# A change to a kernel

A Trainium2 kernel in raw Bass. Each change is traced through the code before it is run; then its result is given, and at the end why.

## The inputs

The reference program's inputs, by name, type and shape:

~~~text
L0_attn_x: float32 [1, 2048, 512]
L0_attn_w_qkv: float32 [512, 1536]
L0_attn_w_out: float32 [512, 512]
L0_attn_q_gain: float32 [16]
L0_ffn_gate_w: float32 [512, 8]
L0_ffn_w_gate: float32 [8, 512, 352]
L0_ffn_w_up: float32 [8, 512, 352]
L0_ffn_w_down: float32 [8, 352, 512]
L0_ffn_sw_gate: float32 [512, 704]
L0_ffn_sw_up: float32 [512, 704]
L0_ffn_sw_down: float32 [704, 512]
~~~

## The kernel

This version passes the check below. Parts that the changes do not touch are left out, as marked.

~~~python
from contextlib import ExitStack
import numpy as np
import concourse.bass as bass
import concourse.mybir as mybir
F32 = mybir.dt.float32
F32R = mybir.dt.float32r
BF16 = mybir.dt.bfloat16
I32 = mybir.dt.int32
U32 = mybir.dt.uint32
ALU = mybir.AluOpType
ACT = mybir.ActivationFunctionType
AX = mybir.AxisListType.X
P = 128
T, D = 2048, 512
NT, KC = T // P, D // P
HEADS, HD = 16, 32
HG = 4
NG = HEADS // HG
CH = 512
NC, TPC = T // CH, CH // P
E, TOPK, FH, FS = 8, 2, 352, 704
MAX_TILES = TOPK * T // P + E - 1
# ... lines 23 to 26 left out
STEP_AT = [0, 4, 12, 24, 40]
# ... lines 28 to 87 left out
def build(nc, x, w_qkv, w_out, q_gain, gate_w, w_gate, w_up, w_down, sw_gate, sw_up, sw_down,
          rope_cos, rope_sin, numbers, out):
    with ExitStack() as ctx:
        def sem(name):
            return ctx.enter_context(nc.semaphore(name))
        BASE = -(-nc.sbuf_base // 32) * 32
        TOP = 229344
        def at(name, offset, shape, dt):
            size = int(np.prod(shape[1:])) * (2 if dt == BF16 else 4)
            assert BASE + offset + size <= TOP, (name, offset, size)
            return nc.alloc_sbuf_tensor_at(name, shape, dt, offset=BASE + offset)
# ... lines 99 to 106 left out
        x_early = at("x_early", 135168, [P, EARLY, D], F32)
        x_late = at("x_late", 167936, [P, NT - EARLY, D], F32)
# ... lines 109 to 135 left out
        scores = ctx.enter_context(nc.psum_tensor("scores", [P, 2, 2, CH], F32))
        bank = [ctx.enter_context(nc.psum_tensor(f"bank{n}", [P, CH], F32)) for n in range(4)]
        y_ps, sums_ps, qkv_ps, turn_ps = bank
# ... lines 139 to 161 left out
        x1 = at("x1", 65536, [P, NT, D], F32)
        x_res = at("x_res", 193536, [P, 4, D], F32)
        rows = at("rows", 106496, [P, 4, D], F32)
        y_raw = at("y_raw", 114688, [P, 4, NG, P], F32)
        wo_l = at("wo_l", 122880, [P, NG, D], F32R)
# ... lines 167 to 169 left out
        wo_raw = at("wo_raw", 176128, [P, NG, D], F32)
        wo_h = at("wo_h", 185344, [P, NG, D], F32R)
# ... lines 172 to 174 left out
        x_first = [at(f"x_first{n}", 16384 + 8192 * (n // 2) + 4096 + 2048 * (n % 2), [P, D], F32) for n in range(TPC)]
        GATE, UP, DOWN = 0, 2 * KC * FH, 4 * KC * FH
        SLOT = 4 * KC * FH + 6 * D
        FIRST_H, SECOND_H = 2 * P + P // 2, 3 * P
        MIXED = P // 2
        GATE_0, UP_0, MIX_0, DOWN_0 = 0, 4 * KC * P, 8 * KC * P, 10 * KC * P
        GATE_1, UP_1, DOWN_1 = 0, 2 * KC * SECOND_H, 4 * KC * SECOND_H
        ffn_w = at("ffn_w", 98304, [P, 2, SLOT], F32R)
        spill = at("spill", 203776, [P, D], F32R)
        raw = at("raw", 167936, [P, SLOT // 2], F32)
        silu = at("silu", 185344, [P, 2, CH], F32)
        hid_h = at("hid_h", 189440, [P, 3, CH], F32R)
        hid_l = at("hid_l", 195584, [P, 3, CH], F32R)
        stage = at("stage", 201728, [P, 2, D], F32)
# ... lines 189 to 212 left out
        x_tile = [at("x_tile0", 201728, [P, D], F32), at("x_tile1", 199424, [P, D], F32)]
        x_second = at("x_second", 203776, [P, D], F32)
# ... lines 215 to 222 left out
        y_tile = at("y_tile", 189440, [P, 2, D], F32)
        extra = at("extra", 133120, [P, 4, TOPK, D], F32)
# ... lines 225 to 243 left out
        xs_dram = nc.dram_tensor("x_sorted", [MAX_TILES * P, D], F32, kind="Internal").ap()
        ys_dram = nc.dram_tensor("y_sorted", [MAX_TILES * P, D], F32, kind="Internal").ap()
        half_dram = nc.dram_tensor("first_half", [T, D], F32, kind="Internal").ap()
# ... lines 247 to 256 left out
        ffn_loaded = [sem(f"ffn_loaded{n}") for n in range(3)]
        ffn_high, ffn_low = sem("ffn_high"), sem("ffn_low")
        gated, silu_done, product_done = sem("gated"), sem("silu_done"), sem("product_done")
        hid_high, hid_low, down_done, down_read = sem("hid_high"), sem("hid_low"), sem("down_done"), sem("down_read")
# ... lines 261 to 277 left out
        out_rows = out.rearrange("b s d -> (b s) d")
        z_ps = [scores[:, n // 2, n % 2] for n in range(4)]
        x1T_ps = [bank[0][:], bank[1][:]]
        def y_of(t):
            return y_raw[:, t % 4] if t >= TPC else y_first[t][:]
        def x_of(t):
            n = (t - TPC) % 8
            if t < TPC:
                return x_first[t][:]
            return rows[:, n] if n < 4 else x_res[:, n - 4]
        logits_ps, counts_ps, part_ps = turn_ps, qkv_ps, qkv_ps
        gate_tile, up_tile, xt_ps, ht_ps, out_tile = scores[:, 0, 0], scores[:, 0, 1], scores[:, 1, 0], scores[:, 1, 1], bank[0]
        LOTS = E + 2
        PIECES = 3
        RAW_AT = [0, KC * FH, 2 * KC * FH]
        def slot_of(lot):
            return (lot + 1) % 2
        def weights_of(lot):
            if 0 < lot < LOTS - 1:
                return w_gate[lot - 1], w_up[lot - 1], w_down[lot - 1]
            half = slice(0, FIRST_H) if lot == 0 else slice(FIRST_H, FS)
            return sw_gate[:, half], sw_up[:, half], sw_down[half, :]
        def raw_at(lot, piece):
            return (0, SECOND_H * KC, RAW_AT[2])[piece] if lot == LOTS - 1 else RAW_AT[piece]
        def areas_of(lot, piece):
            slot, start = slot_of(lot), raw_at(lot, piece)
            if lot == 0 and piece < 2:
                rows_ = raw[:, start:start + KC * FIRST_H].rearrange("p (k n) -> p k n", k=KC)
                full = [ffn_w[:, slot, f:f + 2 * KC * P].rearrange("p (k n) -> p k n", k=KC)
                        for f in ((GATE_0, UP_0)[piece] + low * 2 * KC * P for low in range(2))]
                mixed = [ffn_w[:, slot, f:f + KC * P].rearrange("p (k n) -> p k n", k=KC)[:, :, MIXED * piece:MIXED * (piece + 1)]
                         for f in (MIX_0 + low * KC * P for low in range(2))]
# ... lines 310 to 316 stand in the diff
            if lot == LOTS - 1:
                return [(raw[:, start:start + 2 * D], [ffn_w[:, slot, DOWN_1 + low * 3 * D:DOWN_1 + low * 3 * D + 2 * D] for low in range(2)]),
                        (raw[:, start + 2 * D:start + 3 * D], [ffn_w[:, slot, DOWN_1 + 2 * D:DOWN_1 + 3 * D], spill[:]])]
            first = (GATE, UP, DOWN)[piece]
            n = KC * FH if piece < 2 else 3 * D
            r, full = FH - 2 * P, 2 * D
            if piece < 2:
                cuts = [(P, 0, n)]
            else:
                cuts = [(P, 0, full), (r, full, n)]
            return [(raw[0:p, start + a:start + b],
                     [ffn_w[0:p, slot, first + low * n + a:first + low * n + b] for low in range(2)]) for p, a, b in cuts]
        def shared_chunks(half):
            return [(0, P), (0, P), (MIXED, P)] if half == 0 else [(0, P)] * 3
        def stationary(half, slot, which, low, k, hc):
            if half == 0 and hc == 2:
                first = MIX_0 + (low * KC + k) * P
            elif half == 0:
                first = (GATE_0, UP_0)[which] + (low * KC + k) * 2 * P + hc * P
            else:
# ... lines 337 to 347 stand in the diff
            sp.dma_start(x_of(t), x_rows[t * P:(t + 1) * P, :]).then_inc(x_row_loaded[t % 8], 16)
        def load_piece(sp, lot, piece):
            if lot == 1:
                sp.wait_ge(lot0_low, piece + 1)
            if 1 < lot < LOTS - 1:
                sp.wait_ge(ffn_low, PIECES * (lot - 2) + piece + 1)
            if lot == LOTS - 1:
                sp.wait_ge(ffn_low, PIECES * (lot - 2) + (2, 3, 5)[piece])
            src, start = weights_of(lot)[piece], raw_at(lot, piece)
            to, n = raw[:, start:], src.shape[1]
            if piece < 2:
# ... lines 359 to 366 stand in the diff
            sp.wait_ge(y_ready, NC * NG)
            for t in range(TPC, 2 * TPC):
                load_x_row(sp, t)
            for t in range(2 * TPC, NT):
                if t >= TPC + 8:
                    sp.wait_ge(x1_ready, t - 7)
                load_x_row(sp, t)
                if t == 2 * TPC:
                    sp.wait_ge(sums_done, len(ADDING) * NG)
                    sp.wait_ge(wo_low, NG + 1)
                    for piece in range(PIECES):
                        load_piece(sp, 0, piece)
                sp.wait_ge(y_low, t - 3)
                sp.wait_ge(y_high, t - 3)
                load_y(sp, t)
            for piece in range(2):
                load_piece(sp, 1, piece)
            def store_half(t):
                sp.wait_ge(down_read, t + 1)
                sp.dma_start(half_dram[t * P:(t + 1) * P, :], stage[:, t % 2]).then_inc(half_stored[t % 2], 16)
            for t in range(TPC):
                store_half(t)
            for t in range(TPC, 2 * TPC):
                store_half(t)
            sp.wait_ge(router_steps, R_STEPS)
            load_piece(sp, 1, 2)
            wait_scattered(sp, SCATTER_ORDER[-1])
            for piece in range(PIECES):
                load_piece(sp, 2, piece)
            for n in range(2):
                sp.wait_ge(half_stored[n], 16 * STASHED // 2)
            sp.wait_ge(xs_first_loaded[1], 16)
# ... lines 399 to 402 left out
            for lot in range(3, LOTS):
                for piece in range(PIECES):
                    load_piece(sp, lot, piece)
# ... lines 406 to 412 left out
        def tail_tensor(pe):
            pe.wait_ge(wo_high, NG + 1)
            pe.wait_ge(wo_low, NG + 1)
            for t in range(NT):
# ... lines 417 to 420 left out
                for m, (ys, ws) in enumerate(((y_h, wo_h), (y_l, wo_h), (y_h, wo_l))):
                    for g in range(NG):
                        mm = nc.tensor.matmul(z_ps[t % 4], ys[:, t % 2, g, :], ws[:, g, :],
                                              start=(m == 0 and g == 0), stop=(m == 2 and g == NG - 1))
                mm.then_inc(projected, 1)
# ... lines 426 to 453 left out
        def pe_tile(pe, j, half, odd):
# ... lines 455 to 473 left out
            if has_last(j):
# ... lines 475 to 477 left out
                for k, (k0, kn) in enumerate(HC):
                    mm = nc.tensor.transpose(ht_ps[0:kn, k * P:(k + 1) * P], hidden[:, k0:k0 + kn], ident[:])
                mm.then_inc(hid_turned, 1)
            first = isinstance(j, int) and j == 0
            if is_tile(j):
                tile_product(up_tile, slot, UP, j).then_inc(tile_upped, 1)
            if has_next(j) and not first:
# ... lines 485 to 487 left out
        def pe_tile_down(pe, j):
# ... lines 489 to 497 left out
            for m, (hs, low) in enumerate(((ht_h, 0), (ht_l, 0), (ht_h, 1))):
                for k, (k0, kn) in enumerate(HC):
                    mm = nc.tensor.matmul(out_tile[:], hs[0:kn, k, :], moving(slot_before, DOWN + (low * 3 + k) * D, D, kn),
                                          start=(m == 0 and k == 0), stop=(m == 2 and k == 2))
            mm.then_inc(tile_done, 1)
        def xt_of(i):
            return (xt_second_h, xt_second_l) if isinstance(i, int) and i == 1 else (xt_h, xt_l)
        def tile_product(to, slot, first, j):
            high, low_part = xt_of(j)
            for m, (xs, low) in enumerate(((high, 0), (low_part, 0), (high, 1))):
                for k in range(KC):
                    mm = nc.tensor.matmul(to[:, 0:FH], xs[:, k, :], moving(slot, first + (low * KC + k) * FH, FH),
                                          start=(m == 0 and k == 0), stop=(m == 2 and k == KC - 1))
            return mm
        def turn_x_tile(pe, i, half, odd):
# ... lines 513 to 521 left out
            for k in range(KC):
                mm = nc.tensor.transpose(xt_ps[:, k * P:(k + 1) * P], (x_second if second else x_tile[odd])[:, k * P:(k + 1) * P], ident[:])
            mm.then_inc(xs_turned, 1)
        def pe_turn_x1(pe, s):
# ... lines 526 to 528 left out
            for k in range(KC):
                mm = nc.tensor.transpose(x1T_ps[s % 2][:, k * P:(k + 1) * P], x1[:, s, k * P:(k + 1) * P], ident[:])
            mm.then_inc(x1_turned, 1)
        def pe_parts(pe, c):
# ... lines 533 to 536 left out
            for m, xs in enumerate((x1T_h, x1T_l)):
                for k in range(KC):
                    mm = nc.tensor.matmul(part_ps[0:2 * E, :], gw_split[:, k, :], xs[:, k, c * CH:(c + 1) * CH],
                                          start=(m == 0 and k == 0), stop=(m == 1 and k == KC - 1))
            mm.then_inc(part_done, 1)
        def pe_logits(pe, c):
            pe.wait_ge(part_copied, c + 1)
            for tt in range(TPC):
                t = TPC * c + tt
                mm = nc.tensor.transpose(logits_ps[:, 2 * E * t:2 * E * (t + 1)], part[:, c % 2, tt * P:(tt + 1) * P], ident[0:2 * E, 0:2 * E])
            mm.then_inc(logits_done, 1)
# ... lines 548 to 552 left out
        def moving(slot, first, n, rows_=P):
            return ffn_w[0:rows_, bass.ds(slot, 1), first:first + n].rearrange("p a n -> p (a n)")
        def pe_shared(pe, half):
            lot = half * (LOTS - 1)
            slot = slot_of(lot)
            if half == 0:
                pe.wait_ge(lot0_low, PIECES)
            for c in range(NC + 1):
                for hc, (p0, p1) in enumerate(shared_chunks(half)):
                    b = half * NC + c
                    if c < NC:
                        n = b * 3 + hc
                        if n >= 2:
                            pe.wait_ge(product_done, n - 1)
                        for which in range(1 if p0 else 2):
                            if half == 1 and c == 0 and hc == 0:
                                pe.wait_ge(ffn_low, PIECES * (lot - 1) + which + 1)
                            for m, (xs, low) in enumerate(((x1T_h, 0), (x1T_l, 0), (x1T_h, 1))):
                                for k in range(KC):
                                    mm = nc.tensor.matmul(scores[:, which, n % 2, :], stationary(half, slot, which, low, k, hc),
                                                          xs[:, k, c * CH:(c + 1) * CH],
                                                          start=(m == 0 and k == 0), stop=(m == 2 and k == KC - 1))
                            mm.then_inc(gated, 2 if p0 else 1)
                            if half == 0 and n == 2 and which == 0:
                                pe_parts(pe, 3)
                            if half == 1 and c == 0 and hc == 0 and which == 0:
                                pe_tile_down(pe, MAX_TILES)
                        if half == 0 and n == 0:
                            pe_parts(pe, 2)
                        if half == 0 and n < 2:
                            for s in range(NT - TPC + 2 * n, NT - TPC + 2 * n + 2):
                                pe_turn_x1(pe, s)
                        if half == 0 and 1 <= n < 3:
                            pe_logits(pe, n + 1)
                    if half == 1 and hc == 0 and c == 1:
                        pe.wait_ge(tile_copied, MAX_TILES)
                        pe.wait_ge(ffn_low, PIECES * lot)
                    if hc == 0 and 0 < c < NC:
                        for tt in range(TPC):
                            pe_shared_down(pe, half, slot, c - 1, tt, range(3))
                            if half == 0 and NC * (c - 1) + tt == TOTALS_AFTER:
                                pe_totals(pe)
                            if half == 0 and NC * (c - 1) + tt == COUNT_AFTER:
                                pe_count(pe)
                    if hc == 0 and c == NC:
                        for tt in range(2):
                            pe_shared_down(pe, half, slot, c - 1, tt, range(2))
                        for tt in range(2):
                            pe_shared_down(pe, half, slot, c - 1, tt, range(2, 3))
                        if half == 0:
                            turn_x_tile(pe, 0, 0, 0)
                        for tt in range(2, TPC):
                            pe_shared_down(pe, half, slot, c - 1, tt, range(3))
        def pe_shared_down(pe, half, slot, c, tt, parts):
            b = half * NC + c
            n = NC * b + tt
            if parts[0] == 0 and n >= 2:
                pe.wait_ge(down_read, n - 1)
# ... lines 611 to 620 stand in the diff
            pe.wait_ge(router_steps, CHOSEN_STEPS)
            pe.wait_ge(tables_made, 1)
            nc.tensor.matmul(counts_ps[:, TOTALS:TOTALS + P], chosen_b[:].rearrange("p t e -> p (t e)"), ones_b[:],
                             start=True, stop=True).then_inc(totalled, 1)
        def pe_count(pe):
            pe.wait_ge(router_steps, TOTAL_STEPS)
            pe.wait_ge(earlier_made, 1)
            nc.tensor.matmul(counts_ps[:, 0:(NT + 1) * E], totals_b[:], earlier_b[:].rearrange("p t e -> p (t e)"), start=True, stop=False)
            nc.tensor.matmul(counts_ps[:, 0:NT * E], tri_b[:], chosen_b[:].rearrange("p t e -> p (t e)"), start=False, stop=True).then_inc(counted, 1)
        def act_split_y(act, t):
            act.wait_ge(y_loaded[t % 4], 16 * (t // 4 + 1))
            if t == 0:
                act.wait_ge(scores_ready, 2 * SLOTS * NG)
            if t >= 2:
                act.wait_ge(projected, t - 1)
            nc.scalar.copy(y_h[:, t % 2], y_of(t)).then_inc(y_high, 1)
        def tail_scalar(act):
            for t in range(NT + 2):
                if t + 1 < NT:
                    act_split_y(act, t + 1)
                s = t - NORM_LAG
                if 0 <= s < NT - TPC:
# ... lines 643 to 649 stand in the diff
                        last = nc.scalar.copy(high, src)
                    last.then_inc(lot0_high, 1)
                if t >= TURN_LAG:
                    act_x1T(act, t - TURN_LAG)
                if t in PARTS_AT:
                    act_copy_parts(act, PARTS_AT.index(t))
            act_shared(act, 0)
            act_split_x(act, 0, 0)
            each_tile(act, act_tile)
            act_shared(act, 1)
            act.wait_ge(last_steps, TPC + 3)
            for i in range(TPC // 2):
                t = NT - TPC + i
                nc.scalar.activation(x1[:, t], x1[:, t], ACT.Identity, bias=last_over[:, i:i + 1], scale=last_rstd[:, i:i + 1]).then_inc(out_ready, 1)
            act.wait_ge(out_ready, NT - TPC // 2)
            act.dma_start(out_rows[(NT - TPC // 2 - 1) * P:(NT - TPC // 2) * P, :], x1[:, NT - TPC // 2 - 1]).then_inc(out_stored, 16)
        def act_split_x(act, i, odd):
            act.wait_ge(xs_turned, i + 1)
            if not isinstance(i, int) or i > 1:
                act.wait_ge(tile_upped, i)
            elif i:
                act.wait_ge(down_done, NT)
            else:
                act.wait_ge(hid_low, 3 * NC)
            nc.scalar.copy(xt_of(i)[0][:], xt_ps.rearrange("p (k n) -> p k n", k=KC)).then_inc(xt_high, 1)
            if not isinstance(i, int) or i + 2 < MAX_TILES:
                act.dma_start(x_tile[odd][:], xs_dram[bass.ds((i + 2) * P, P), :]).then_inc(xs_loaded[odd], 16)
        def act_tile(act, j, half, odd):
            if is_tile(j):
                act.wait_ge(tile_gated, j + 1)
                if has_last(j):
                    act.wait_ge(tile_hidden, j)
# ... lines 682 to 697 left out
        def act_norm(act, c, src, done, tiles=range(TPC)):
            act.wait_ge(ln_ready, c + 1 if done is x1_ready else NC + c + 1)
            for i in tiles:
                nc.scalar.activation(x1[:, TPC * c + i], src(i), ACT.Identity, bias=mean_over[:, c % 2, i:i + 1], scale=rstd[:, c % 2, i:i + 1]).then_inc(done, 1)
# ... lines 702 to 705 left out
        def act_shared(act, half):
            for c in range(NC):
                b = half * NC + c
                for hc, (p0, p1) in enumerate(shared_chunks(half)):
                    n = b * 3 + hc
                    act.wait_ge(gated, 2 * n + 1)
                    if n >= 2:
                        act.wait_ge(hid_low, n - 1)
# ... lines 714 to 717 left out
                    nc.scalar.activation(silu[p0:p1, n % 2], scores[0:p1 - p0, 0, n % 2, :], ACT.Silu).then_inc(silu_done, 1)
# ... lines 719 to 723 left out
                    nc.scalar.copy(hid_h[p0:p1, hc], silu[p0:p1, n % 2]).then_inc(hid_high, 1)
# ... lines 725 to 731 left out
                    if half == 1 and 3 * c + hc in APPLY_AT:
                        ready = APPLY_AT.index(3 * c + hc)
# ... lines 734 to 755 left out
        NORM_LAG = 5
        PARTS_AT = [TURN_LAG + TPC, TURN_LAG + 2 * TPC]
        STASHED = 2 * TPC
        SCATTER_ORDER = (2, 3, 0, 1)
        def wait_scattered(engine, c):
            sent = TOPK * TPC * (SCATTER_ORDER.index(c) + 1)
            for n in range(UNDERWAY):
                engine.wait_ge(scattered[n], 16 * ((sent - n + UNDERWAY - 1) // UNDERWAY))
        EXTRAS_AT = [(), (0,), (1, 2), (3,), (4, 5, 6), (7,), (10,), (11,), (12,), (14,), (), (15,)]
        EXTRAS_AFTER = [(), (8, 9), (13,), ()]
        STATS_AT = [3, 6, 9]
        NORM_AT = [5, 8]
        THIRD_AT = 10
        APPLY_AT = [5, 9, 11]
        LOT0_HIGH_AT = [8, 10, 12]
        LOT0_LOW_AT = [9, 10, 13]
        def tail_vector(dve):
            for t in range(NT + 2):
                if t < NT:
                    dve.wait_ge(projected, t + 1)
                    if t % 4 == 0 and t:
                        dve.wait_ge(ln_ready, t // 4)
                    dve.wait_ge(x_row_loaded[t % 8], 16 * (t // 8 + 1))
                    nc.vector.tensor_tensor(x_of(t), z_ps[t % 4], x_of(t), ALU.add).then_inc(res_added, 1)
                    dve.wait_ge(res_added, t + 1)
                    nc.vector.bn_stats(stats[:, t % TPC], x_of(t)).then_inc(ln_steps, 1)
                if t >= TURN_LAG:
                    dve_x1T(dve, t - TURN_LAG)
                if t < NT and t % TPC == TPC - 1:
                    c = t // TPC
                    dve.wait_ge(ln_steps, LN_STEPS * c + 4)
                    layernorm(LN_STEPS * c + 4, c)
# ... lines 788 to 794 stand in the diff
            each_tile(dve, dve_tile)
            dve_shared(dve, 1)
            first = slice(0, TPC - 1)
            dve.wait_ge(last_powered, 1)
            nc.vector.scalar_tensor_tensor(last_over[:, first], moments[:, first, 0], -1.0, last_rstd[:, first], ALU.mult, ALU.mult).then_inc(last_steps, 1)
            for i in range(TPC // 2, TPC):
                t = NT - TPC + i
                dve.wait_ge(last_powered, 1 if i < TPC - 1 else 2)
                nc.vector.tensor_scalar(x1[:, t], x1[:, t], moments[:, i, 0:1], last_rstd[:, i:i + 1],
                                        ALU.subtract, ALU.mult).then_inc(last_ready, 1)
        def third_deviations(dve):
            dve.wait_ge(ln_steps, THIRD - 5)
            for i in range(TPC):
                nc.vector.bn_aggr(moments[:, i], stats[:, i]).then_inc(ln_steps, 1)
            dve.wait_ge(ln_steps, THIRD - 1)
            nc.vector.tensor_scalar(var_eps[:], moments[:, :, 1], LN_EPS, None, ALU.add).then_inc(ln_steps, 1)
        def pool_third(pool):
            pool.wait_ge(half_made, 1)
            pool.wait_ge(ln_steps, THIRD)
            pool.wait_ge(out_ready, TPC)
            nc.gpsimd.tensor_tensor(rstd[:, 0], var_eps[:], minus_half[:].broadcast_to([P, TPC]), ALU.pow).then_inc(third_powered, 1)
        def last_deviations(dve, tt):
            n = THIRD
            tiles = [tt] if tt == TPC - 1 else range(TPC - 1)
            done_ = TPC if tt == TPC - 1 else 0
            dve.wait_ge(ln_steps, n + tt + 1)
            for i in tiles:
                nc.vector.bn_aggr(moments[:, i], stats[:, i]).then_inc(last_steps, 1)
            dve.wait_ge(last_steps, done_ + len(tiles))
            part = slice(tiles[0], tiles[-1] + 1)
            nc.vector.tensor_scalar(last_var[:, part], moments[:, part, 1], LN_EPS, None, ALU.add).then_inc(last_steps, 1)
        def pool_last(pool, n):
# ... lines 827 to 831 left out
        def dve_split_x(dve, i):
            dve.wait_ge(xt_high, i + 1)
            high, low = xt_of(i)
            nc.vector.tensor_tensor(low[:], xt_ps.rearrange("p (k n) -> p k n", k=KC), high[:].bitcast(F32),
                                    ALU.subtract).then_inc(xt_low, 1)
        def dve_tile(dve, j, half, odd):
            if has_last(j):
                dve.wait_ge(ht_high, j)
                nc.vector.tensor_tensor(ht_l[:, 0:2], ht_ps[:, 0:2 * P].rearrange("p (k n) -> p k n", k=2),
                                        ht_h[:, 0:2].bitcast(F32), ALU.subtract)
                nc.vector.tensor_tensor(ht_l[0:FH - 2 * P, 2], ht_ps[0:FH - 2 * P, 2 * P:3 * P],
                                        ht_h[0:FH - 2 * P, 2].bitcast(F32), ALU.subtract).then_inc(ht_low, 1)
            first = isinstance(j, int) and j == 0
            if first:
                dve_split_x(dve, 1)
            if is_tile(j):
                dve.wait_ge(tile_silu, j + 1)
                dve.wait_ge(tile_upped, j + 1)
                if has_last(j):
                    dve.wait_ge(hid_turned, j)
                nc.vector.tensor_tensor(hidden[:], silu_t[:], up_tile[:, 0:FH], ALU.mult).then_inc(tile_hidden, 1)
            if has_next(j) and not first:
                dve_split_x(dve, j + 1)
        def final_norm(dve, c):
            n = LN_STEPS * (NC + c) + 4
            dve.wait_ge(ln_steps, n)
            layernorm(n, NC + c)
        def dve_x1T(dve, s):
            dve.wait_ge(x1T_high, s + 1)
            nc.vector.tensor_tensor(x1T_l[:, :, s * P:(s + 1) * P],
                                    x1T_ps[s % 2].rearrange("p (k n) -> p k n", k=KC),
                                    x1T_h[:, :, s * P:(s + 1) * P].bitcast(F32), ALU.subtract).then_inc(x1T_low, 1)
        def dve_shared(dve, half):
            for c in range(NC):
                b = half * NC + c
                for hc, (p0, p1) in enumerate(shared_chunks(half)):
                    n = b * 3 + hc
                    dve.wait_ge(gated, 2 * n + 2)
                    dve.wait_ge(silu_done, n + 1)
                    nc.vector.tensor_tensor(silu[p0:p1, n % 2], silu[p0:p1, n % 2], scores[p0:p1, 0 if p0 else 1, n % 2, :], ALU.mult).then_inc(product_done, 1)
                    if n == 6 * NC - 1:
# ... lines 873 to 879 stand in the diff
                    for part, at_ in enumerate(ROUTER_AT):
                        if half == 0 and n == at_:
                            router(dve, part)
                    if half == 1:
                        if 3 * c + hc < THIRD_AT:
                            for t in EXTRAS_AT[3 * c + hc]:
                                add_extras(dve, t)
                        if 3 * c + hc in STATS_AT:
                            dve_stats(dve, STATS_AT.index(3 * c + hc))
                        if 3 * c + hc in NORM_AT:
                            final_norm(dve, NORM_AT.index(3 * c + hc))
                        if 3 * c + hc == THIRD_AT:
                            third_deviations(dve)
                        if 3 * c + hc == THIRD_AT + 1:
                            dve.wait_ge(third_powered, 1)
                            nc.vector.scalar_tensor_tensor(mean_over[:, 0], moments[:, :, 0], -1.0, rstd[:, 0], ALU.mult, ALU.mult).then_inc(ln_ready, 1)
                            add_extras(dve, NT - 1, range(1, TOPK))
                for tt in range(TPC):
                    n = 4 * b + tt
                    t = n % NT
                    if n == COPY_AFTER + 1:
                        dve.wait_ge(totalled, 1)
                        done(nc.vector.tensor_copy(totals_b[:], counts_ps[:, TOTALS:TOTALS + P]))
                        assert step[0] == TOTAL_STEPS
                    if half == 0 and c == NC - 1 and tt == 2:
                        dve_split_x(dve, 0)
                    dve.wait_ge(down_done, n + 1)
                    if half == 0 and t < STASHED:
                        if n >= 2:
                            dve.wait_ge(half_stored[n % 2], 16 * (n // 2))
                        nc.vector.tensor_tensor(stage[:, n % 2], bank[n % 2][:], x1[:, t], ALU.add).then_inc(down_read, 1)
                    else:
# ... lines 912 to 917 left out
                        nc.vector.tensor_tensor(x1[:, t], bank[n % 2][:], x1[:, t], ALU.add).then_inc(down_read, 1)
# ... lines 919 to 954 left out
        def router(dve, part):
            ve = nc.vector
            wide = [P, NT, E]
            if part == 0:
                dve.wait_ge(logits_done, NC)
                both = logits_ps[:, 0:NT * 2 * E].rearrange("p (t n) -> p t n", n=2 * E)
                done(ve.tensor_copy(logits[:], both[:, :, 0:E]))
                done(ve.tensor_tensor(logits[:], logits[:], both[:, :, E:2 * E], ALU.add))
# ... lines 963 to 965 left out
                done(ve.tensor_tensor(shares[:], logits[:], row_max[:].unsqueeze(2).broadcast_to(wide), ALU.subtract))
# ... lines 967 to 980 left out
            elif part == 2:
# ... lines 982 to 986 left out
                for n, far in enumerate((1, 2, 4)):
                    done(ve.tensor_tensor(scan[:, n + 1, 4:], scan[:, n, 4:], scan[:, n, 4 - far:E + 4 - far], ALU.add))
                begun = scan[:, 3, 3:E + 3]
                done(ve.scalar_tensor_tensor(place[:], begun.unsqueeze(1).broadcast_to(wide), float(P),
                                             counts_ps[:, 0:NT * E].rearrange("p (t e) -> p t e", e=E), ALU.mult, ALU.add))
                done(ve.tensor_tensor(placed[:], chosen[:], place[:].unsqueeze(1).broadcast_to([P, TOPK, NT, E]), ALU.mult))
                done(ve.tensor_reduce(place_float[:], placed[:], AX, ALU.add))
                done(ve.tensor_copy(place_int[:], place_float[:]))
                assert step[0] == PLACE_STEPS, step[0]
            elif part == 3:
                dve.wait_ge(router_exp, 1)
                done(ve.tensor_reduce(row_sum[:], shares[:], AX, ALU.add))
                done(ve.reciprocal(row_sum[:], row_sum[:]))
                done(ve.tensor_tensor(product[:], chosen[:, 0], shares[:], ALU.mult))
                done(ve.tensor_reduce(weight[:, 0], product[:], AX, ALU.add))
            elif part == 4:
                done(ve.tensor_tensor(product[:], chosen[:, 1], shares[:], ALU.mult))
                done(ve.tensor_reduce(weight[:, 1], product[:], AX, ALU.add))
                for k in range(TOPK):
                    done(ve.tensor_tensor(weight[:, k], weight[:, k], row_sum[:], ALU.mult))
            elif part == 5:
                done(ve.tensor_scalar(tile_start[:], scan[:, 3, 3:E + 3], 1.0, None, ALU.add))
                done(ve.tensor_copy(start_int[:], tile_start[:]))
                shape = [P, MAX_TILES, E - 1]
                done(ve.tensor_tensor(ended[:], scan[:, 3, 4:E + 3].unsqueeze(1).broadcast_to(shape),
                                      tile_numbers[:].unsqueeze(2).broadcast_to(shape), ALU.is_le))
                done(ve.tensor_reduce(tile_expert[:], ended[:], AX, ALU.add))
            else:
                done(ve.tensor_copy(tile_slot[:], tile_expert[:]))
                done(ve.tensor_scalar(tile_slot[:], tile_slot[:], 1, None, ALU.bitwise_and))
                done(ve.tensor_scalar(tile_expert[:], tile_expert[:], 1.0, float(PIECES), ALU.add, ALU.mult))
                done(ve.tensor_copy(tile_needs[:], tile_expert[:]))
# ... lines 1019 to 1025 stand in the diff
            for src, (high, low) in areas:
                one = ones[0:src.shape[0], 0:1].broadcast_to(list(src.shape))
                last = nc.gpsimd.tensor_tensor(high, src, one, ALU.mult)
            last.then_inc(ffn_high, 1)
            pool.wait_ge(ffn_high, m + 1)
            for src, (high, low) in areas:
                last = nc.gpsimd.tensor_tensor(low, src, high.bitcast(F32), ALU.subtract)
            last.then_inc(ffn_low, 1)
        def pool_split_wo(pool, piece):
            if piece == 0:
                pool.wait_ge(wo_loaded, 32)
                for which in range(2):
                    pool.wait_ge(turn_stored[which], 32 * NC * NG)
            if piece < NG:
                raw_part, high, low = wo_raw[:, piece], wo_h[:, piece], wo_l[:, piece]
                one = ones[:, 0:1].broadcast_to([P, D])
            else:
                raw_part, high, low = gw_raw[:], gw_split[:, :, 0:E], gw_split[:, :, E:2 * E]
                one = ones[:, 0:1].unsqueeze(2).broadcast_to([P, KC, E])
            nc.gpsimd.tensor_tensor(high, raw_part, one, ALU.mult).then_inc(wo_high, 1)
            pool.wait_ge(wo_high, piece + 1)
            nc.gpsimd.tensor_tensor(low, raw_part, high.bitcast(F32), ALU.subtract).then_inc(wo_low, 1)
        def tail_gpsimd(pool):
            for t in range(NT):
                pool.wait_ge(y_high, t + 1)
                if t >= 2:
                    pool.wait_ge(projected, t - 1)
                nc.gpsimd.tensor_tensor(y_l[:, t % 2], y_of(t), y_h[:, t % 2].bitcast(F32), ALU.subtract).then_inc(y_low, 1)
            nc.gpsimd.memset(minus_half[:], -0.5).then_inc(half_made, 1)
            pool.wait_ge(x1_ready, NT)
            pool.wait_ge(router_steps, 4)
            nc.gpsimd.affine_select(out=earlier_b[:], in_=same_b[:].unsqueeze(1).broadcast_to([P, NT + 1, E]), compare_op=ALU.is_gt, fill=0.0,
                                    base=0, pattern=[[E, NT + 1], [0, E]], channel_multiplier=-1).then_inc(earlier_made, 1)
# ... lines 1059 to 1077 left out
            pool.wait_ge(hid_low, 3 * NC)
# ... lines 1079 to 1081 left out
            for lot in range(2, LOTS):
                if lot >= 3:
                    pool.wait_ge(tile_done, pool.value_load(start_int[0:1, lot - 2:lot - 1], min_val=1, max_val=MAX_TILES + 1))
                for piece in range(PIECES):
                    split_piece(pool, lot, piece)
# ... lines 1087 to 1122 left out
        def load_w(sp, g):
            for part in range(3):
                col = part * D + g * P
# ... lines 1126 to 1128 left out
        def _(sp):
# ... lines 1130 to 1133 left out
            for to, of in ((cos, rope_cos), (sin, rope_sin)):
                sp.dma_start(to[:].rearrange("p c t f -> p (c t) f"), of.rearrange("(t p) f -> p t f", p=P)).then_inc(tables_loaded, 16)
            sp.dma_start(gain[:], q_gain.rearrange("(a h) -> a h", a=1).broadcast_to([P, HEADS])).then_inc(tables_loaded, 16)
            sp.dma_start(tile_numbers[:], numbers.rearrange("(a h) -> a h", a=1).broadcast_to([P, MAX_TILES])).then_inc(numbers_loaded, 16)
            def fill_zeros(part):
# ... lines 1139 to 1141 left out
                sp.dma_start(rows.rearrange("r d -> (r d)").rearrange("(p m n) -> p m n", p=P, n=P),
                             zeros[:].unsqueeze(1).broadcast_to([P, D // P, P])).then_inc(zero_filled, 16)
# ... lines 1144 to 1149 left out
            def stack(g, c, which):
                C = NC * g + c
                stacked, to = ((q_stacked, q_stack[:, c % 2]), (k_stacked, k_stack[:, :, c * CH:(c + 1) * CH]))[which]
# ... lines 1153 to 1161 left out
                for s, part in enumerate(parts):
                    sp.dma_start(to[s * HD:(s + 1) * HD].bitcast(F32),
# ... lines 1164 to 1208 left out
        def pe_project(g, c, tt):
# ... lines 1210 to 1218 left out
            for m, (xs, ws) in enumerate(((xT_h, wqkv_h), (xT_l, wqkv_h), (xT_h, wqkv_l))):
                if tt == 0 and c == 0 and m == 2:
                    nc.tensor.wait_ge(w_low, g + 1)
                for k in range(KC):
                    mm = nc.tensor.matmul(qkv_ps[:, 0:3 * P], xs[:, k, tok], ws[:, k, :],
                                          start=(m == 0 and k == 0), stop=(m == 2 and k == KC - 1))
            mm.then_inc(qkv_done, 1)
        def pe_turn_x(t):
# ... lines 1227 to 1233 left out
            for k in range(KC):
                mm = nc.tensor.transpose(xT_bank(t)[:, k * P:(k + 1) * P], x_tile_in(t)[:, k * P:(k + 1) * P], ident[:])
            mm.then_inc(x_turned, 1)
        def pe_turn(g, c, which):
# ... lines 1238 to 1246 left out
            for tt in range(TPC):
                mm = nc.tensor.transpose(turn_ps[:, tt * P:(tt + 1) * P],
                                         qk[c % 2][:, which, tt].rearrange("p h d -> p (h d)"), ident[:])
            mm.then_inc(turned, 1)
        def pe_scores(g, slot):
# ... lines 1252 to 1258 left out
            for p in range(2):
# ... lines 1260 to 1264 left out
                for hh in range(2):
                    h = 2 * p + hh
                    by_product = slot in MASK_BY_PRODUCT
                    mm = nc.tensor.matmul(scores[:, p, hh, lo:CH], k_stack[0:3 * HD, h, j * P:(j + 1) * P],
                                          q_stack[0:3 * HD, i % 2, h, lo:CH], start=True, stop=not by_product)
                    if by_product:
                        mm = nc.tensor.matmul(scores[:, p, hh, lo:lo + P], ident_b[:], mask_b[:],
                                              start=False, stop=True)
                mm.then_inc(scores_ready, 1)
# ... lines 1274 to 1290 left out
        def pe_values(g, slot):
# ... lines 1292 to 1300 left out
            if slot in direct_of(g):
                first = min(direct_of(g) & set(range(STEP_AT[i], STEP_AT[i + 1]))) == slot
                if first and (later(g) or i):
                    nc.tensor.wait_ge(sums_read, step)
                for h in range(HG):
                    nc.tensor.matmul(sums_ps[HD * h:HD * (h + 1), lo:CH], ones[:], exponents(g, slot)[:, h, lo:CH],
                                     start=first, stop=(slot == last))
            for h in range(HG):
                mm = nc.tensor.matmul(y_ps[HD * h:HD * (h + 1), lo:CH],
                                      v_sb[:, j, HD * h:HD * (h + 1)], exponents(g, slot)[:, h, lo:CH],
                                      start=(slot == STEP_AT[i]), stop=(slot == last))
            mm.then_inc(pv_done, 1)
        def pe_sums(g, i):
            nc.tensor.wait_ge(sum_dve, added(g, STEP_AT[i + 1] - 1))
            for h in range(HG):
                mm = nc.tensor.matmul(sums_ps[HD * h:HD * (h + 1), :], ones[:], key_sum[:, h, :],
                                      start=False, stop=(STEP_AT[i + 1] - 1 not in direct_of(g)))
            mm.then_inc(sums_done, 1)
# ... lines 1319 to 1431 left out
        def dve_x_low(t):
            nc.vector.wait_ge(xT_high, t + 1)
            nc.vector.tensor_tensor(xT_l[:, :, t * P:(t + 1) * P], xT_bank(t).rearrange("p (k n) -> p k n", k=KC),
                                    xT_h[:, :, t * P:(t + 1) * P].bitcast(F32), ALU.subtract).then_inc(xT_low, 1)
# ... lines 1436 to 1477 left out
        def rotate(engine, which, C, c, products, done):
            half, shape = HD // 2, [P, TPC, HG // 2, HD // 2]
            even, prod = qk[c % 2][:, which, :, 0::2, :], rope_prod[:, which]
            first, second = even[:, :, :, 0:half], even[:, :, :, half:HD]
            cs, sn = [table[:, c].unsqueeze(2).broadcast_to(shape) for table in (cos, sin)]
            engine.wait_ge(normed, C + 1)
            engine.tensor_tensor(prod[:, 0], second, sn, ALU.mult)
            engine.tensor_tensor(prod[:, 1], first, sn, ALU.mult)
            engine.tensor_tensor(first, first, cs, ALU.mult)
            engine.tensor_tensor(second, second, cs, ALU.mult).then_inc(products, 1)
            engine.wait_ge(products, C + 1)
            engine.tensor_tensor(first, first, prod[:, 0], ALU.subtract).then_inc(done, 1)
            engine.tensor_tensor(second, second, prod[:, 1], ALU.add).then_inc(done, 1)
        def dve_turn_low(g, c, which):
            n = 2 * (NC * g + c) + which
            nc.vector.wait_ge(turn_high, n + 1)
            nc.vector.tensor_tensor(turned_l[:, which], turn_ps[:], turned_h[:, which].bitcast(F32),
                                    ALU.subtract).then_inc(turn_low, 1)
# ... lines 1496 to 1522 left out
        def dve_shift(dve):
# ... lines 1524 to 1531 left out
            nc.vector.tensor_scalar(shift[:], shift[:], EXP_SAFE, 0.0, ALU.subtract, ALU.max).then_inc(shift_steps, 1)
# ... lines 1533 to 1570 left out
        def pool_split_w(g):
            nc.gpsimd.wait_ge(w_high, g + 1)
            nc.gpsimd.tensor_tensor(wqkv_l[:], wqkv_raw[:], wqkv_h[:].bitcast(F32), ALU.subtract).then_inc(w_low, 1)
# ... lines 1574 to 1608 left out
def kernel(L0_attn_x, L0_attn_w_qkv, L0_attn_w_out, L0_attn_q_gain, L0_ffn_gate_w, L0_ffn_w_gate, L0_ffn_w_up,
# ... lines 1610 to 1612 left out
    half = HD // 2
# ... lines 1614 to 1621 left out
    args = [nc.dram_tensor(name, a.shape, mybir.dt.from_np(a.dtype), kind="ExternalInput").ap()
            for name, a in arrays.items()]
    out = nc.dram_tensor("out", L0_attn_x.shape, F32, kind="ExternalOutput").ap()
# ... lines 1625 to 1627 left out
~~~

## The check

Each version is built for the chip and then run in the instruction-level simulator with its race detector on. The run must end, and the outputs must be finite and agree with the reference within bounds. A version can fail by a data race, a semaphore race, a deadlock, NaN or inf, wrong values, a read of memory that it has not written, or a refusal by the build. The simulator fills memory that was never written with NaN and refuses most reads of bytes that still belong to an earlier tile. The race detector takes semaphore waits and drains, with what follows from them, as order. Queue order serves between TensorE's matmuls and transposes, except in the row-tile case below; on another engine it does not order a compute instruction's write after an earlier compute instruction's read, whatever the distance. It also counts as data races, when nothing orders them, two engines on one PSUM bank and 32-partition quadrant, reads included; two matmuls from different row tiles of one tiling mode into one bank and quadrant; and two Pool instructions in which different Q7 cores both read or both write the same 16 partitions, the cores being counted from each operand's start partition. A wait on an engine's compute instruction covers its earlier compute instructions. Most reads of SBUF or PSUM bytes last written under another tensor's name are refused, padding included.

## Change 1, to the kernel above

~~~diff
--- before.py
+++ after.py
@@ -310,7 +310,7 @@
                 return [(rows_[:, :, 0:2 * P], full), (rows_[:, :, 2 * P:FIRST_H], mixed)]
             if lot == 0:
                 return [(raw[p0:p1, start + a:start + b], [ffn_w[p0:p1, slot, DOWN_0 + low * 3 * D + a:DOWN_0 + low * 3 * D + b] for low in range(2)])
-                        for p0, p1, a, b in ((0, P, 0, 2 * D), (MIXED, P, 2 * D, 3 * D))]
+                        for p0, p1, a, b in ((0, P, 0, 2 * D), (MIXED, P, 2 * D, 3 * D), (0, MIXED, 2 * D, 3 * D))]
             if lot == LOTS - 1 and piece < 2:
                 n, first = KC * SECOND_H, (GATE_1, UP_1)[piece]
                 return [(raw[:, start:start + n], [ffn_w[:, slot, first + low * n:first + (low + 1) * n] for low in range(2)])]
@@ -337,11 +337,10 @@
                 first = (GATE_1, UP_1)[which] + (low * KC + k) * SECOND_H + hc * P
             return ffn_w[:, slot, first:first + P]
         def shared_down(half, slot, low, hc):
-            p0, p1 = shared_chunks(half)[hc]
             if half == 1 and (low, hc) == (1, 2):
                 return spill[:]
             first = (DOWN_0, DOWN_1)[half] + (low * 3 + hc) * D
-            return ffn_w[p0:p1, slot, first:first + D]
+            return ffn_w[:, slot, first:first + D]
         def load_y(sp, t):
             sp.dma_start(y_of(t), y_dram[:, :, t * P:(t + 1) * P].rearrange("g p t -> p g t")).then_inc(y_loaded[t % 4], 16)
         def load_x_row(sp, t):
@@ -359,8 +358,8 @@
                 sp.dma_start(to[:, 0:KC * n].rearrange("p (k n) -> p k n", k=KC), src.rearrange("(k p) n -> p k n", p=P)).then_inc(ffn_loaded[piece], 16)
             else:
                 sp.dma_start(to[:, 0:2 * D].rearrange("p (k n) -> p k n", k=2), src[0:2 * P].rearrange("(k p) n -> p k n", p=P)).then_inc(ffn_loaded[piece], 16)
-                p0 = MIXED if lot == 0 else 0
-                sp.dma_start(to[p0:p0 + src.shape[0] - 2 * P, 2 * D:3 * D], src[2 * P:]).then_inc(ffn_loaded[piece], 16)
+                for p0 in (0, MIXED) if lot == 0 else (0,):
+                    sp.dma_start(to[p0:p0 + src.shape[0] - 2 * P, 2 * D:3 * D], src[2 * P:]).then_inc(ffn_loaded[piece], 16)
         def tail_sync(sp):
             for n in range(2):
                 sp.wait_ge(y_stored[n], 16 * NC * NG // 2)
@@ -611,10 +610,10 @@
             pe.wait_ge(hid_high, 3 * b + parts[-1] + 1)
             pe.wait_ge(hid_low, 3 * b + parts[-1] + 1)
             for k in parts:
-                k0, k1 = shared_chunks(half)[k]
-                for m, (hs, low) in enumerate(((hid_h, 0), (hid_l, 0), (hid_h, 1))):
-                    mm = nc.tensor.matmul(bank[n % 2][:], hs[k0:k1, k, tt * P:(tt + 1) * P], shared_down(half, slot, low, k),
-                                          start=(m == 0 and k == 0), stop=(m == 2 and k == 2))
+                both = half == 0 and k == 2
+                for hs, low in ((hid_h, 0), (hid_h, 1)) if both else ((hid_h, 0), (hid_l, 0), (hid_h, 1)):
+                    mm = nc.tensor.matmul(bank[n % 2][:], hs[:, k, tt * P:(tt + 1) * P], shared_down(half, slot, low, k),
+                                          start=(k == 0 and hs is hid_h and low == 0), stop=(k == 2 and low == 1))
             if parts[-1] == 2:
                 mm.then_inc(down_done, 1)
         def pe_totals(pe):
@@ -643,7 +642,7 @@
                     act_norm(act, s // TPC, lambda i: x_of(s - s % TPC + i), x1_ready, [s % TPC])
                 if t in LOT0_HIGH_AT:
                     piece = LOT0_HIGH_AT.index(t)
-                    act.wait_ge(ffn_loaded[piece], 16 if piece < 2 else 32)
+                    act.wait_ge(ffn_loaded[piece], 16 if piece < 2 else 48)
                     if piece == 0:
                         act.wait_ge(pv_done, SLOTS * NG)
                     for src, (high, low) in areas_of(0, piece):
@@ -788,7 +787,11 @@
                 if t in LOT0_LOW_AT:
                     piece = LOT0_LOW_AT.index(t)
                     dve.wait_ge(lot0_high, piece + 1)
-                    for src, (high, low) in areas_of(0, piece):
+                    areas = areas_of(0, piece)
+                    if piece == 2:
+                        src, (high, low) = areas.pop()
+                        nc.vector.memset(low, 0.0)
+                    for src, (high, low) in areas:
                         last = nc.vector.tensor_tensor(low, src, high.bitcast(F32), ALU.subtract)
                     last.then_inc(lot0_low, 1)
             dve_shared(dve, 0)
@@ -873,7 +876,8 @@
                         add_extras(dve, NT - 1, range(1))
                     dve.wait_ge(product_done, n + 1)
                     dve.wait_ge(hid_high, n + 1)
-                    nc.vector.tensor_tensor(hid_l[p0:p1, hc], silu[p0:p1, n % 2], hid_h[p0:p1, hc].bitcast(F32), ALU.subtract).then_inc(hid_low, 1)
+                    low_part = hid_h[0:p0, hc] if p0 else hid_l[:, hc]
+                    nc.vector.tensor_tensor(low_part, silu[p0:p1, n % 2], hid_h[p0:p1, hc].bitcast(F32), ALU.subtract).then_inc(hid_low, 1)
                     if half == 0 and n < 2:
                         for s in range(NT - TPC + 2 * n, NT - TPC + 2 * n + 2):
                             dve_x1T(dve, s)
@@ -1019,7 +1023,7 @@
                 assert step[0] == R_STEPS, step[0]
         def split_piece(pool, lot, piece):
             m = PIECES * (lot - 1) + piece
-            pool.wait_ge(ffn_loaded[piece], (16 if piece < 2 else 32) * (lot + 1))
+            pool.wait_ge(ffn_loaded[piece], 16 * (lot + 1) if piece < 2 else 32 * (lot + 1) + 16)
             if lot == LOTS - 1 and piece == 2:
                 pool.wait_ge(half_stored[1], 16 * STASHED // 2)
             areas = areas_of(lot, piece)
~~~

### Trace

1. The hunks, in order.
 - `areas_of`, lot 0 piece 2: a third area on partitions 0..63, columns 2D..3D, in `raw` and `ffn_w`.
 - `shared_down`: all 128 partitions for every chunk.
 - `load_piece`: lot 0 loads `src[2 * P:]` twice, at partitions 0 and 64; `ffn_loaded[2]` gets 48.
 - `pe_shared_down`: full-K operands; two matmuls for half 0, k = 2; new start/stop expressions.
 - `tail_scalar`: wait 32 becomes 48.
 - `tail_vector`: the third low area is set to zero with a memset.
 - `dve_shared`: the low part for the mixed chunk goes to `hid_h[0:64, 2]`.
 - `split_piece`: the piece-2 count becomes 32*(lot+1)+16.

2. Algebra of the mixed chunk. FIRST_H = 2*128+64 = 320, so chunk 2 has 64 rows, held at partitions 64..127. After the change `hid_h[:, 2]` holds lo(h) in 0..63 and hi(h) in 64..127. The high weight slot holds hi(W) in both halves; the low slot holds 0 in 0..63 and lo(W) in 64..127. The matmul with low = 0 gives lo(h)hi(W) + hi(h)hi(W); with low = 1 it gives 0 + hi(h)lo(W). That equals the earlier three terms. Values agree.

3. DMA shapes. `src` for lot 0 piece 2 is `sw_down[0:320]`; `src[256:]` has 64 rows. `to[0:64, 2D:3D]` and `to[64:128, 2D:3D]` match. `raw` starts piece 2 at 2*4*352 = 2816; the column range is 3840..4352, and SLOT/2 = 8704/2 = 4352. In bounds. The bytes are 183296..185344, the same columns that partitions 64..127 already used, issued after `wo_low` NG+1 and `sums_done`.

4. Counts on `ffn_loaded[2]`. Lot 0 adds 16*3 = 48, and ACT waits 48 for piece 2. Lot 1 adds 32, total 80; `32 * 2 + 16` = 80. Lot 2: 112 = 32*3+16. Last lot 9: 48 + 9*32 = 336 = 32*10+16. Could lot 1's completions fill lot 0's count? Lot 1 piece 2 is issued after `sp.wait_ge(lot0_low, piece + 1)` = 3, which follows `lot0_high` 3, which follows the full 48. No mixing.

5. Splitting lot 0, piece 2. ACT at t = 12 runs three copies, the third from `raw[0:64]` into `ffn_w[0:64, 1, 6144:6656]`; the last one increments `lot0_high`, covering all three. DVE at t = 13 waits `lot0_high` 3, pops the third area, and sets its low target, columns 5120+1536+1024 = 7680..8192, to zero. The loop then runs the other two and increments `lot0_low`, whose wait covers the memset as an earlier DVE instruction. PE waits `lot0_low` PIECES before half 0. Every byte the K=128 moving operand reads is written under `ffn_w`: 0..63 and 64..127, high and low.
 Is WAR on `raw[0:64]` kept now that DVE does not read it? The reader is ACT, and ACT → `lot0_high` → DVE → `lot0_low` → SP orders it.

6. Old tenants of the newly written `ffn_w` partitions. Slot 1 begins at 98304+34816 = 133120; the low columns are bytes 163840..165888, the high ones 157696..159744. These columns were already written on partitions 64..127 in the same piece by the same engines. A tenant confined to partitions 0..63 would be new; the allocations at 189 to 212, at 215 to 222 and some others are left out. A 16-partition `part` of 2 x 512 fp32 needs 4096 bytes, more than either 2048-byte gap, so it cannot lie wholly in one. The printed tenants such as `x_early` span 128 partitions.

7. Is the memset legal? The target is F32R in SBUF, 64 partitions from 0, value 0. VectorE writes F32R elsewhere through `tensor_tensor`. The Trainium skill does not say that a memset may or may not carry float32r; it describes memset over 4-byte elements without a dtype limit. Zero is exact in any rounding. This stays an open build risk.

8. `low_part` write. For p0 = 64 the inputs are `silu[64:128]` and `hid_h[64:128, 2]`, both starting in quadrant 2; the skill's VectorE page makes hangs a matter of two SBUF inputs in different quadrants, which these are not. The output starts at partition 0. A shift between input and output exists on ACT in the printed `silu[p0:p1]` from `scores[0:p1 - p0]`; for VectorE the held model explicitly tracks the output's quadrant separately. 64 partitions at start 0 fit. Input and output regions are disjoint, and the dtype stays F32R.

9. Hazards on `hid_h[0:64, 2]`. First trip b = 0, n = 2: DVE waits `product_done` 3 and `hid_high` 3, writes, and increments `hid_low` to 3. PE with parts up to 2 waits `hid_high` 3 and `hid_low` 3 before reading all 128 partitions. Both halves are written.
 Middle trip b = 1, n = 5: does DVE overwrite while PE still reads block 0? Before leaving c = 0, DVE waited `down_done` n+1 for tt = 0..3, that is 4. Those downs read `hid_h[:, 2]`, so the write follows the reads. At b = 3 DVE has waited 12 likewise.
 Bytes 193536..195584 held `x_res[:, 0]`: the ACT norm reads precede the ACT copy that increments `hid_high`, and the DVE statistics were waited on through `ln_steps`. Covered.

10. Half 1. ACT at n = 14 writes `hid_h[:, 2]` whole. DVE's last mixed write is n = 11, `hid_low` 12; ACT waits `hid_low` >= 13. WAW is ordered. The ACT wait against PE reads is among 719 to 723, left out; the same matmuls already read `hid_h[64:128, 2]`, and DVE itself waits `down_done` 16 before starting half 1 work that raises `hid_low` to 13, so the order follows from printed lines. `low_part` there is `hid_l[:, hc]`, as before with p0 = 0.

11. Accumulation flags. Half 0: start holds only at k = 0 with `hid_h`, low 0; at k = 1 and 2 it is false. Stop at k = 2, low = 1 is the final matmul. Half 1: (hid_h,0), (hid_l,0), (hid_h,1); the k = 0 start occurs once and stop on the last. For the split call, range(2) then range(2, 3) for tt 0 and 1 alternate `bank[0]` and `bank[1]`; one open group per bank. The increment with `parts[-1] == 2` is unchanged. The row tile at partition 64 disappears from the down product, so all its matmuls now share one full-height tile.

12. Later reuse of `ffn_w` slot 1 by lot 2. Pool waits `hid_low` 12 and lines 1079 to 1081 are left out. The down matmuls that read the new partitions already read partitions 64..127 of the same chunk, so whatever orders those reads orders these. `spill` is used only in half 1, and `shared_down` returns it unchanged. `hid_l[64:128, 2]` is not written in half 0 and, with `both` true, not read.

13. Weighing. Counts, hazards, flags and algebra close. The riskiest new access is the K=128 read of `hid_h[:, 2]`, closed by `pe.wait_ge(hid_low, 3 * b + parts[-1] + 1)` on the read side and by DVE's `down_done` waits on the rewrite side. What remains is the F32R memset at build, and a small tenant among unprinted allocations. The forecast is a pass, with a build refusal as the main alternative.

Verdict before the run: it passes the check (chance of passing: 75 in 100).

### Result

The version was refused by the build.

~~~text
AssertionError: memset: ap has dtype dt.float32r, which MEMSET cannot write (the compiler back end fails NEFF generation with NCC_IXCG864, an ISA check); memset a float32 bitcast of the access pattern instead, ap.bitcast(dt.float32), which fills it with the constant's float32 bits (a float32r matmul truncates the low 12 mantissa bits of whatever the tile holds)
  line 1629, in kernel: build(nc, *args, out)
  line 1539, in build: @block.vector
  line 1574, in _: tail_vector(dve)
  line 793, in tail_vector: nc.vector.memset(low, 0.0)
~~~

## Trying a fix

Step 7 left this open as a build risk: line 793, `nc.vector.memset(low, 0.0)`, receives an `ffn_w` view of dtype float32r, which MEMSET cannot write. The repair must pass a float32 bitcast there; zero has the same bits, and the matmuls still read `ffn_w` as F32R.

~~~diff
--- before.py
+++ after.py
@@ -791,5 +791,5 @@
                     if piece == 2:
                         src, (high, low) = areas.pop()
-                        nc.vector.memset(low, 0.0)
+                        nc.vector.memset(low.bitcast(F32), 0.0)
                     for src, (high, low) in areas:
                         last = nc.vector.tensor_tensor(low, src, high.bitcast(F32), ALU.subtract)
~~~

The bitcast keeps the address, shape and tensor name, so waits and written bytes stay as traced. A second fault may hide behind the refusal: lot 0 ends at column 8192 of 8704, so columns 7680..8704 leave 4096 bytes on partitions 0..63, bytes 163840..167936. Step 6 counted 2048 only. A left-out 4096-byte tenant such as `part` could lie there. A pass is somewhat likelier than that. Chance of passing: 58 in 100.

The patched version passed the check.

The pass confirms that the bitcast view is accepted and that no second fault showed behind the refusal; the patched version was not run on a chip. The patch cures the fault for the check: the same bytes are zeroed and nothing of the change is given up. The forecast's tenant in 163840..167936 was a guess at left-out lines, offered as a possibility; no fault of that kind was reported. No other printed place needs mending.

## Why change 1 failed

The deciding rule comes from the message: the build tests the dtype of a memset's target, not the value written. Before the change the low halves in the printed code were produced by `tensor_tensor` subtractions, which the rule does not concern. The message's truncation of the low 12 mantissa bits leaves a zero unchanged, so the float32 fill gives the matmul the intended operand.

On a chip. The build refuses this version, so no program exists and nothing reaches a chip.

The trace in hindsight. Step 7 reached the right line and went wrong in weighing it. It argued "VectorE writes F32R elsewhere through `tensor_tensor`", carrying a permission from one instruction to another, and "Zero is exact in any rounding", which concerns the value and not the operand's legality. Step 13 then ranked the risk below a pass. The printed kernel shows no memset on a tile that it declares F32R; its one printed memset fills `minus_half`, whose declaration is left out. With many lines left out that is a weak warning.

Step 6 also argues loosely: its size argument takes the low gap as 2048 bytes, though lot 0 leaves the columns after it free as well, so it does not settle the earlier tenants. The patched version's pass shows that no fault was reported there. The counts on `ffn_loaded[2]`, 48, 80, 112 and 336, hold on recounting, and the patched version passed with those lines unchanged.

To carry over. When a change adds a memset, look up the declared dtype of its target: a float32r access pattern is refused by the build even for 0.0, though `tensor_tensor` writes the same tile, and a float32 bitcast of the target is accepted.
